# A change to a kernel

A Trainium2 kernel in raw Bass. Each change is traced through the code before it is run; then its result is given, and at the end why.

## The reference

~~~python
import numpy as np
import jax
import jax.numpy as jnp
def _softmax(x, axis=-1):
    return jax.nn.softmax(x, axis=axis)
def _gelu(x):
    return jax.nn.gelu(x, approximate=True)
def _silu(x):
    return jax.nn.silu(x)
def _sigmoid(x):
    return jax.nn.sigmoid(x)
def _layernorm(x, axis=-1, eps=1e-05):
    m = jnp.mean(x, axis=axis, keepdims=True)
    v = jnp.var(x, axis=axis, keepdims=True)
    return (x - m) / jnp.sqrt(v + eps)
def _scatter_add(tgt, idx, src, axis=0):
    return tgt.at[idx].add(src)
def _segment_sum(src, seg, n):
    return jax.ops.segment_sum(src, seg, n)
kernel_name = 'mk_rec_standalone_d1_rec_r8_120f6f'
def setup_inputs(seed: int=0):
    np.random.seed(seed)
    _w = jnp.asarray
    def _rec_inputs():
        import jax
        import jax.numpy as jnp
        _rk = jax.random.key(seed)
        r_x = -0.000611745 + 1.00059 * jax.random.normal(jax.random.fold_in(_rk, 1), (2048, 39, 16), jnp.float32)
        return r_x
    r_x = _rec_inputs()
    def _L0_rec_setup():
        import jax, jax.numpy as jnp
        import numpy as np
        key = jax.random.key(seed)
        k1, k2, k3 = jax.random.split(key, 3)
        B, M, D = (512, 39, 16)
        H = [128, 128]
        x = jax.random.normal(k1, (B, M, D), dtype=jnp.float32)
        W0 = jax.random.normal(k2, (1, M * M, H[0]), dtype=jnp.float32) * 0.05
        W1 = jax.random.normal(k3, (1, M * H[0], H[1]), dtype=jnp.float32) * 0.05
        return {'x': x, 'W0': W0, 'W1': W1}
    _L0_rec_all = _L0_rec_setup()
    _L0_rec_in = {k: v for k, v in _L0_rec_all.items() if k in ('W0', 'W1')}
    del _L0_rec_all
    return {'r_x': r_x, 'L0_rec_W0': _L0_rec_in['W0'], 'L0_rec_W1': _L0_rec_in['W1']}
def reference(r_x, L0_rec_W0, L0_rec_W1):
    import jax
    import jax.numpy as jnp
    def _L0_rec_ref(x, W0, W1):
        import jax, jax.numpy as jnp
        import numpy as np
        m = x.shape[1]
        x0 = x
        xk = x
        outs = []
        for W in (W0, W1):
            Hk = xk.shape[1]
            Hn = W.shape[-1]
            Wr = W.reshape(m, Hk, Hn)
            xk = jnp.einsum('bid,bjd,ijh->bhd', x0, xk, Wr)
            outs.append(xk)
        result = jnp.concatenate(outs, axis=1)
        return jnp.sum(result, axis=-1)
    y = _L0_rec_ref(r_x, L0_rec_W0, L0_rec_W1)
    return y
_drawn_inputs = setup_inputs
def setup_inputs(seed=0):
    import zlib
    import numpy as np
    out = dict(_drawn_inputs(seed))
    spreads = {}
    factors = {}
    for name, (base, spread) in spreads.items():
        noise = np.random.default_rng([zlib.crc32(name.encode()), seed]).standard_normal(out[name].shape)
        drawn = base * np.exp(spread * noise) if base else spread * noise
        out[name] = jnp.asarray(drawn.astype(out[name].dtype))
    for name, factor in factors.items():
        out[name] = (out[name] * factor).astype(out[name].dtype)
    return out
~~~

## The kernel

This version passes the check below. Lines that stand in the diff are not repeated here, as marked.

~~~python
from contextlib import ExitStack
import numpy as np
import concourse.bass as bass
from concourse import mybir
F32 = mybir.dt.float32
F32R = mybir.dt.float32r
ALU = mybir.AluOpType
COPY = mybir.ActivationFunctionType.Copy
SQUARE = mybir.ActivationFunctionType.Square
P = 128
B, M, D = 2048, 39, 16
H = 128
GC = 512
NG = B * D // GC
TILES = 7
FULL = TILES - 1
LEFT = range(18, 30)
LEFT_HI, LEFT_HI2, LEFT_LO = 0, M, 2 * M
NQ = GC // P
BQ = P // D
MI = M + 1
CB = 8
NB = CB * GC // D
# ... lines 24 to 38 stand in the diff
def pair_slots():
    left = set(LEFT)
    cap = [FULL * len(range(v, P, M)) for v in range(M)]
    own = {(i, i): i for i in range(M) if i not in left}
    for i in range(M):
        for s in range(1, (M + 1) // 2):
            j = (i + s) % M
            own[min(i, j), max(i, j)] = i
    count = [0] * M
    for v in own.values():
        count[v] += 1
    for v in range(M):
        while count[v] < cap[v]:
            back, queue, found = {v: None}, [v], None
            while queue and found is None:
                a = queue.pop(0)
                for u in range(M):
                    if u not in back and own[min(u, a), max(u, a)] == u:
                        back[u] = a
                        queue.append(u)
                        if count[u] > cap[u]:
                            found = u
                            break
            u = found
            while back[u] is not None:
                a = back[u]
                own[min(u, a), max(u, a)] = a
                u = a
            count[found] -= 1
            count[v] += 1
    assert count == cap
    free = {v: [(t, m) for t in range(FULL) for m in range(v, P, M)] for v in range(M)}
    slots = [(*free[v].pop(), v, i + j - v) for (i, j), v in sorted(own.items())]
# ... lines 72 to 92 stand in the diff
        x1 = sb("x1", [P, 2, GC])
        x1th = sb("x1th", [P, 2, NQ, H], F32R)
        x1tl = sb("x1tl", [P, 2, NQ, H], F32R)
        xdr = sb("xdr", [P, 2, NQ, MI])
        xdhl = sb("xdhl", [P, 2, NQ, 2, MI], F32R)
        xbd = sb("xbd", [P, 2, NQ, 2, BQ, MI], F32R)
        outs = sb("outs", [P, 2, NB])
        idn = sb("idn", [P, P])
        ring = ctx.enter_context(nc.psum_tensor("ring", [P, RING, GC], F32))
        acc = ctx.enter_context(nc.psum_tensor("acc", [P, 2, GC], F32))
# ... lines 103 to 109 stand in the diff
        ident_in = sem("ident_in")
        sel_ready = sem("sel_ready")
        w0_sum = sem("w0_sum")
        w0_high = sem("w0_high")
        w0_ready = sem("w0_ready")
        xbd_zero = sem("xbd_zero")
        w1_in = sem("w1_in")
        w1_high = sem("w1_high")
        w1_ready = sem("w1_ready")
# ... lines 119 to 130 stand in the diff
        main_done = sem("main_done")
        x1_ready = sem("x1_ready")
        turned = sem("turned")
        x1t_high = sem("x1t_high")
        x1t_low = sem("x1t_low")
        g_done = sem("g_done")
        g_high = sem("g_high")
        g_low = sem("g_low")
        fin_done = sem("fin_done")
        out1_ready = sem("out1_ready")
        out2_ready = sem("out2_ready")
# ... lines 142 to 161 stand in the diff
            n = t - back
            return (0, n) if n >= 0 else (-1, n + TILES)
        def g_at(gi, q):
            b0 = ((gi - 1) % CB) * (NB // CB) + q * BQ
            return slice(b0, b0 + BQ)
        def g_psum(q):
            return pg[:, q % 2, 0:BQ * MI].rearrange("p (b i) -> p i b", b=BQ)
        block = ctx.enter_context(nc.Block())
        @block.sync
# ... lines 171 to 176 stand in the diff
                n = min(NW, M - NW * p)
                if p:
                    sp.wait_ge(w1_ready, p)
                sp.dma_start(outs[:, :, :].rearrange("p a b -> p (a b)")[:, 0:n * H],
                             w1[:, NW * p * H:(NW * p + n) * H])\
                  .then_inc(w1_in if p < PIECES - 1 else outs_dma, 16)
            def blocks(g, gi, first):
# ... lines 184 to 191 stand in the diff
                    sp.dma_start(xbd[rows, s, :, :, b, :].rearrange("p q s i -> p (q s) i").bitcast(F32),
                                 xdhl[rows, s, :, :, :].rearrange("p q s i -> p (q s) i").bitcast(F32))\
                      .then_inc(xbd_in[s], 16)
            def send(c):
                sp.wait_ge(out1_ready, c + 1)
                sp.wait_ge(out2_ready, c + 1)
                sp.dma_start(out[c], outs[:, :, :]).then_inc(outs_dma, 16)
# ... lines 199 to 212 stand in the diff
                        for p in range(PPG * gi + 1, min(PPG * (gi + 1) + 1, PIECES)):
                            w1_load(p)
            load_x(0, 0)
# ... lines 216 to 221 stand in the diff
            load_x(0, 1)
            load_x(0, 2)
            w1_load(0)
            chunk(0, True, False)
            with sp.Fori(1, NCH - 1) as j:
                chunk(j, False, False)
            chunk(NCH - 1, False, True)
            send(NCH - 1)
# ... lines 230 to 278 stand in the diff
                    pe.wait_ge(x1t_low, g + 1)
                    pe.wait_ge(xbd_in[s], 16 * BQ * nth(j, gi, 2))
                    if after_final is not None:
                        pe.wait_ge(out2_ready, after_final)
                if not (fresh and q < 2):
                    pe.wait_ge(g_low, NQ * g + q - 1)
                o = pg[:, q % 2, 0:BQ * MI]
                xh = xbd[:, s, q, 0, :, :].rearrange("p b i -> p (b i)")
                xl = xbd[:, s, q, 1, :, :].rearrange("p b i -> p (b i)")
                nc.tensor.matmul(o, x1th[:, s, q, :], xh, start=True, stop=False)
                nc.tensor.matmul(o, x1th[:, s, q, :], xl, start=False, stop=False)
                nc.tensor.matmul(o, x1tl[:, s, q, :], xh, start=False, stop=True).then_inc(g_done, 1)
            def final(c):
                pe.wait_ge(g_low, CB * NQ * (c + 1))
                pe.wait_ge(w1_ready, PIECES)
                o = pg[:, 0, 0:NB]
                for i in range(M):
                    nc.tensor.matmul(o, w1h[:, i, :], gh[:, i, :], start=i == 0, stop=False)
                    nc.tensor.matmul(o, w1l[:, i, :], gh[:, i, :], start=False, stop=False)
                    last = nc.tensor.matmul(o, w1h[:, i, :], gl[:, i, :], start=False, stop=i == M - 1)
                last.then_inc(fin_done, 1)
            def chunk(j, first, last):
# ... lines 301 to 313 stand in the diff
                                       j if gi == 1 and not first else None)
# ... lines 315 to 329 stand in the diff
        @block.scalar
        def _(act):
            def high(g, gi, t, first):
                s = buf(gi, t)
                if not (first and gi == 0 and t < RING):
# ... lines 335 to 347 stand in the diff
            def x_split(j, gi, first):
# ... lines 349 to 355 stand in the diff
                act.wait_ge(xd_in[gi % 2], 16 * nth(j, gi, 2))
                if not first:
                    act.wait_ge(xbd_in[gi % 2], 16 * BQ * (nth(j, gi, 2) - 1))
                nc.scalar.activation(xdhl[:, gi % 2, :, 0, :], xdr[:, gi % 2, :, :], COPY).then_inc(xd_high, 1)
# ... lines 360 to 366 stand in the diff
                if q == 0 and freed is not None:
                    act.wait_ge(fin_done, freed)
                    act.wait_ge(out1_ready, freed)
                nc.scalar.activation(gh[:, :, g_at(gi + 1, q)], g_psum(q), COPY).then_inc(g_high, 1)
            def final_out(c):
                act.wait_ge(fin_done, c + 1)
                act.wait_ge(outs_dma, 16 * (c + 1))
                nc.scalar.activation(outs[:, 1, :], pg[:, 0, 0:NB], COPY).then_inc(out2_ready, 1)
            def w1_piece(p):
                n = min(NW, M - NW * p)
                if p < PIECES - 1:
                    act.wait_ge(w1_in, 16 * (p + 1))
                else:
                    act.wait_ge(outs_dma, 16)
                nc.scalar.activation(w1h[:, NW * p:NW * p + n, :],
                                     outs[:, :, :].rearrange("p a b -> p (a b)")[:, 0:n * H], COPY)\
                  .then_inc(w1_high, 1)
            def chunk(j, first, last):
                for gi in range(CB):
                    g = CB * j + gi
                    prev = not (first and gi == 0)
                    more = not (last and gi == CB - 1)
                    piece = PPG * gi if first else PIECES
# ... lines 390 to 406 stand in the diff
                        w1_piece(piece)
                    high(g, gi, 4, first)
                    high(g, gi, 5, first)
                    if prev:
                        g_high_part(g - 1, gi - 1, 0, j if gi == 1 and not first else None)
                        g_high_part(g - 1, gi - 1, 1, None)
                    if piece + 1 < PIECES:
                        w1_piece(piece + 1)
                    high(g, gi, 6, first)
                    if prev:
                        g_high_part(g - 1, gi - 1, 2, None)
            x_split(0, 0, True)
            xd_split(0, 0, True)
            act.wait_ge(consts_in, 48)
# ... lines 421 to 429 stand in the diff
            chunk(NCH - 1, False, True)
            g_high_part(NG - 2, CB - 2, 3, None)
            x1_out(NG - 1, CB - 1)
            turned_high(NG - 1, CB - 1)
            for q in range(NQ):
                g_high_part(NG - 1, CB - 1, q, None)
# ... lines 436 to 453 stand in the diff
                else:
                    nc.vector.tensor_tensor(fh[96:P, s, :], f[96:P, s, :], fh[96:P, s, :], ALU.subtract)\
                      .then_inc(low_dve, 1)
# ... lines 457 to 463 stand in the diff
                nc.vector.tensor_tensor(gl[:, :, g_at(gi + 1, q)], g_psum(q), gh[:, :, g_at(gi + 1, q)],
                                        ALU.subtract).then_inc(g_low, 1)
            def chunk(j, first, last):
# ... lines 467 to 503 stand in the diff
            with dve.Fori(1, NCH - 1) as j:
                chunk(j, False, False)
            chunk(NCH - 1, False, True)
            g_low_part(NG - 2, CB - 2, 3)
            turned_low(NG - 1, CB - 1)
            for q in range(NQ):
# ... lines 510 to 518 stand in the diff
                pool.wait_ge(x_high, g + 1)
                nc.gpsimd.tensor_tensor(xhl[LO_ROW:P, gi % 2, :], xs[LO_ROW:P, gi % XSB, :],
                                        xhl[LO_ROW:P, gi % 2, :], ALU.subtract).then_inc(x_low, 1)
            def xd_split(g, gi):
                pool.wait_ge(xd_high, g + 1)
                nc.gpsimd.tensor_tensor(xdhl[:, gi % 2, :, 1, :], xdr[:, gi % 2, :, :], xdhl[:, gi % 2, :, 0, :],
                                        ALU.subtract).then_inc(xd_low, 1)
            def w1_piece(p):
                n = min(NW, M - NW * p)
                pool.wait_ge(w1_high, p + 1)
                nc.gpsimd.tensor_tensor(w1l[:, NW * p:NW * p + n, :],
                                        outs[:, :, :].rearrange("p a b -> p (a b)")[:, 0:n * H]
                                        .rearrange("p (n h) -> p n h", h=H),
                                        w1h[:, NW * p:NW * p + n, :], ALU.subtract).then_inc(w1_ready, 1)
            def first_out(c):
                pool.wait_ge(g_low, CB * NQ * (c + 1))
                pool.wait_ge(outs_dma, 16 * (c + 1))
                nc.gpsimd.tensor_tensor(outs[:, 0, :], gh[:, M, :], gl[:, M, :], ALU.add)\
                  .then_inc(out1_ready, 1)
            def chunk(j, first, last):
                for gi in range(CB):
# ... lines 540 to 553 stand in the diff
                        first_out(j - 1)
# ... lines 555 to 566 stand in the diff
            chunk(NCH - 1, False, True)
            first_out(NCH - 1)
def kernel(r_x, L0_rec_W0, L0_rec_W1):
    import concourse.bacc as bacc
    from concourse.bass_utils import run_bass_kernel_spmd
    x = np.asarray(r_x)
    w0 = np.asarray(L0_rec_W0).reshape(M, M, H)
    w1 = np.asarray(L0_rec_W1).reshape(M, H, H)
    xt = x.transpose(1, 0, 2).reshape(M, NG, GC)
    xa = np.ascontiguousarray(xt[np.arange(P) % M].transpose(1, 0, 2))
# ... lines 577 to 597 stand in the diff
    out = nc.dram_tensor("out_dram", (NCH, P, 2, NB), F32, kind="ExternalOutput").ap()
    build(nc, *args, out)
    r = run_bass_kernel_spmd(nc, [{f"{n}_dram": a for n, a in arrays.items()}], core_ids=[0])
    got = r.results[0]["out_dram"]
    return np.ascontiguousarray(got.transpose(0, 3, 2, 1)).reshape(B, 2 * H)
~~~

## The check

Each version is built for the chip and then run in the instruction-level simulator with its race detector on. The run must end, and the outputs must be finite and agree with the reference within bounds. A version can fail by a data race, a semaphore race, a deadlock, NaN or inf, wrong values, a read of memory that it has not written, or a refusal by the build. The simulator fills memory that was never written with NaN and refuses most reads of bytes that still belong to an earlier tile. The race detector takes semaphore waits and drains, with what follows from them, as order. Queue order serves between TensorE's matmuls and transposes, except in the row-tile case below; on another engine it does not order a compute instruction's write after an earlier compute instruction's read, whatever the distance. It also counts as data races, when nothing orders them, two engines on one PSUM bank and 32-partition quadrant, reads included; two matmuls from different row tiles of one tiling mode into one bank and quadrant; and two Pool instructions in which different Q7 cores both read or both write the same 16 partitions, the cores being counted from each operand's start partition. A wait on an engine's compute instruction covers its earlier compute instructions. Most reads of SBUF or PSUM bytes last written under another tensor's name are refused, padding included.

## Change 1, to the kernel above

~~~diff
--- before.py
+++ after.py
@@ -24,15 +24,23 @@
 NCH = NG // CB
 LO_ROW = 64
 LO_AT = 2 * M
-POOL_LO = (0, 1, 3, 5)
-DVE_LO = (2, 4, 6)
+REP = (0, 2, 4)
+LOADED = (1, 3, 5)
+WHOLE = (1, 3)
+SPLIT = (0, 2, 4, 5)
+POOL_PROD = (1, 3)
+DVE_PROD = (0, 2, 4, 5)
+POOL_LOW = (2, 5)
+DVE_LOW = (0, 4, FULL)
+HIGHS = (*SPLIT, FULL)
+ORDER = (*HIGHS, *WHOLE)
+MAINS = [0, 1, 2, 3, None, 4, 5, FULL]
 NW = 4
 PIECES = -(-M // NW)
-FILLS = [("rep", t) for t in range(4)] + [("turn", 0)] + [("rep", t) for t in range(4, TILES)]
-STEPS = len(FILLS)
-POS = {f: k for k, f in enumerate(FILLS)}
+STEPS = len(MAINS)
+SLOT = {0: 0, 2: 1, "turn": 2, 4: 3}
+FILL_AT = {1: ("turn", 0), 2: (4, 0), 5: (0, 1), 7: (2, 1)}
 RING = 4
-AHEAD = 3
 G_AT = {4: (0, 1), 5: (2,), 6: (3,)}
 XSB = 4
 PPG = 2
@@ -72,21 +80,23 @@
     for i in LEFT:
         slots += [(FULL, r + i, i, i) for r in (LEFT_HI, LEFT_HI2, LEFT_LO)]
     return slots
-def build(nc, xa, xd, w0a, w0b, w1, sel, ident, out):
+def build(nc, xa, xb, xd, w0a, w0b, w1, sel, ident, out):
     with ExitStack() as ctx:
         def sb(name, shape, dt=F32):
             return ctx.enter_context(nc.sbuf_tensor(name, shape, dt))
         def sem(name):
             return ctx.enter_context(nc.semaphore(name))
-        w0h = sb("w0h", [P, TILES, H], F32R)
-        w0l = sb("w0l", [P, TILES, H], F32R)
-        selr = sb("selr", [P, TILES, P], F32R)
+        w0h = sb("w0h", [P, len(HIGHS), H], F32R)
+        w0l = sb("w0l", [P, len(HIGHS), H], F32R)
+        w0w = sb("w0w", [P, len(WHOLE), H])
+        selr = sb("selr", [P, len(REP), P], F32R)
         w1h = sb("w1h", [P, M, H], F32R)
         w1l = sb("w1l", [P, M, H], F32R)
         gh = sb("gh", [P, MI, NB], F32R)
         gl = sb("gl", [P, MI, NB], F32R)
         xs = sb("xs", [P, XSB, GC])
         xhl = sb("xhl", [P, 2, GC], F32R)
+        xr = sb("xr", [P, len(LOADED), GC])
         f = sb("f", [P, RING, GC])
         fh = sb("fh", [P, RING, GC], F32R)
         fl = sb("fl", [P, RING, GC], F32R)
@@ -103,7 +113,7 @@
         pg = ctx.enter_context(nc.psum_tensor("pg", [P, 2, GC], F32))
         f_flat = f[:, :, :].rearrange("p s c -> p (s c)")
         x1_flat = x1[:, :, :].rearrange("p s c -> p (s c)")
-        sel_raw = f_flat[:, 0:TILES * P]
+        sel_raw = f_flat[:, 0:len(REP) * P]
         w0a_raw = f_flat[:, 2 * GC:2 * GC + TILES * H]
         w0b_raw = x1_flat[:, 0:TILES * H]
         consts_in = sem("consts_in")
@@ -119,12 +129,14 @@
         xs_in = [sem(f"xs_in{n}") for n in range(XSB)]
         x_high = sem("x_high")
         x_low = sem("x_low")
+        xr_in = [sem(f"xr_in{n}") for n in range(len(LOADED))]
         xd_in = [sem("xd_in0"), sem("xd_in1")]
         xd_high = sem("xd_high")
         xd_low = sem("xd_low")
         xbd_in = [sem("xbd_in0"), sem("xbd_in1")]
         rep_done = sem("rep_done")
-        prod_done = sem("prod_done")
+        prod_dve = sem("prod_dve")
+        prod_pool = sem("prod_pool")
         high_done = sem("high_done")
         low_dve = sem("low_dve")
         low_pool = sem("low_pool")
@@ -142,20 +154,30 @@
         outs_dma = sem("outs_dma")
         def tile_n(g, t):
             return TILES * g + t + 1
-        def full_n(g, t):
-            return FULL * g + t + 1
+        def nth_of(tiles, g, t):
+            return len(tiles) * g + tiles.index(t) + 1
         def nth(j, gi, bufs):
             return CB // bufs * j + gi // bufs + 1
-        def wait_used(eng, g, t):
-            if t < FULL:
-                eng.wait_ge(prod_done, full_n(g, t))
+        def wait_product(eng, g, t):
+            if t in POOL_PROD:
+                eng.wait_ge(prod_pool, nth_of(POOL_PROD, g, t))
             else:
-                eng.wait_ge(high_done, tile_n(g, t))
+                eng.wait_ge(prod_dve, nth_of(DVE_PROD, g, t))
+        def wait_high(eng, g, t):
+            eng.wait_ge(high_done, nth_of(HIGHS, g, t))
         def wait_low(eng, g, t):
-            if t in POOL_LO:
-                eng.wait_ge(low_pool, len(POOL_LO) * g + POOL_LO.index(t) + 1)
+            if t in POOL_LOW:
+                eng.wait_ge(low_pool, nth_of(POOL_LOW, g, t))
             else:
-                eng.wait_ge(low_dve, len(DVE_LO) * g + DVE_LO.index(t) + 1)
+                eng.wait_ge(low_dve, nth_of(DVE_LOW, g, t))
+        def wait_f_free(eng, g, gi, t, first):
+            if not (first and gi == 0 and t < RING):
+                dg, dt = before(gi, t, RING)
+                if dt in WHOLE:
+                    eng.wait_ge(main_done, tile_n(g + dg, dt))
+                else:
+                    wait_high(eng, g + dg, dt)
+                    wait_low(eng, g + dg, dt)
         def buf(gi, t):
             return (TILES * gi + t) % RING
         def before(gi, t, back):
@@ -171,6 +193,8 @@
         def _(sp):
             def load_x(j, gi):
                 sp.dma_start(xs[:, gi % XSB, :], xa[CB * j + gi]).then_inc(xs_in[gi % XSB], 16)
+            def load_right(g, n):
+                sp.dma_start(xr[:, n, :], xb[g, n]).then_inc(xr_in[n], 16)
             def load_xd(j, gi):
                 sp.dma_start(xdr[:, gi % 2, :, :], xd[CB * j + gi]).then_inc(xd_in[gi % 2], 16)
             def w1_load(p):
@@ -184,8 +208,6 @@
                 sp.wait_ge(xd_low, g + 1)
                 if first:
                     sp.wait_ge(xbd_zero, 1)
-                else:
-                    sp.wait_ge(turned, g)
                 s = gi % 2
                 for b in range(BQ):
                     rows = slice(D * b, D * b + D)
@@ -199,14 +221,20 @@
             def chunk(j, first, last):
                 for gi in range(CB):
                     g = CB * j + gi
+                    if not (last and gi == CB - 1):
+                        for n in (0, 1):
+                            wait_product(sp, g, LOADED[n])
+                            load_right(g + 1, n)
+                    if not (first and gi == 0):
+                        sp.wait_ge(main_done, TILES * g)
                     if not (last and gi + XSB - 1 >= CB):
-                        if not (first and gi == 0):
-                            sp.wait_ge(prod_done, FULL * g)
-                            sp.wait_ge(x_low, g)
                         load_x(j, gi + XSB - 1)
                     blocks(g, gi, first and gi < 2)
                     if not (last and gi + 2 >= CB):
                         load_xd(j, gi + 2)
+                    if not (last and gi == CB - 1):
+                        wait_product(sp, g, LOADED[2])
+                        load_right(g + 1, 2)
                     if gi == 2 and not first:
                         send(j - 1)
                     if first:
@@ -216,6 +244,8 @@
             sp.dma_start(sel_raw, sel).then_inc(consts_in, 16)
             sp.dma_start(w0a_raw, w0a).then_inc(consts_in, 16)
             sp.dma_start(w0b_raw, w0b).then_inc(consts_in, 16)
+            for n in range(len(LOADED)):
+                load_right(0, n)
             load_xd(0, 0)
             load_xd(0, 1)
             sp.dma_start(idn[:, :], ident).then_inc(ident_in, 16)
@@ -230,49 +260,39 @@
             sp.wait_ge(outs_dma, 16 * (NCH + 1))
         @block.tensor
         def _(pe):
-            def fill_rep(g, gi, t, slot):
+            def fill_rep(g, gi, t, first):
+                if not (first and gi == 0):
+                    wait_product(pe, g - 1, t)
                 if t == 0:
-                    pe.wait_ge(x_high, g + 1)
                     pe.wait_ge(x_low, g + 1)
-                nc.tensor.matmul(ring[:, slot, :], selr[:, t, :], xhl[:, gi % 2, :],
+                nc.tensor.matmul(ring[:, SLOT[t], :], selr[:, REP.index(t), :], xhl[:, gi % 2, :],
                                  start=True, stop=True).then_inc(rep_done, 1)
-            def fill_turn(g, gi, slot):
+            def fill_turn(g, gi, fresh):
                 pe.wait_ge(x1_ready, g + 1)
+                if not fresh:
+                    pe.wait_ge(x1t_low, g)
                 for q in range(NQ):
-                    last = nc.tensor.transpose(ring[:, slot, q * H:(q + 1) * H],
+                    last = nc.tensor.transpose(ring[:, SLOT["turn"], q * H:(q + 1) * H],
                                                x1[:, gi % 2, q * P:(q + 1) * P], idn[:, :])
                 last.then_inc(turned, 1)
-            def fill(g, gi, k, first):
-                kind, t = FILLS[k]
-                if first and gi == 0 and kind == "turn":
-                    return
-                if k >= RING:
-                    wait_used(pe, g, FILLS[k - RING][1])
-                elif FILLS[k + STEPS - RING][0] == "rep":
-                    if not (first and gi == 0):
-                        wait_used(pe, g - 1, FILLS[k + STEPS - RING][1])
-                elif first and gi == 1:
-                    wait_used(pe, 0, FILLS[k][1])
-                elif not (first and gi == 0):
-                    pe.wait_ge(x1t_low, g - 1)
-                if kind == "rep":
-                    fill_rep(g, gi, t, k % RING)
-                else:
-                    fill_turn(g - 1, gi - 1, k % RING)
             def main(g, gi, t, fresh):
                 if t == 0 and not fresh:
                     pe.wait_ge(x1_ready, g - 1)
-                pe.wait_ge(high_done, tile_n(g, t))
+                s, o = buf(gi, t), acc[:, gi % 2, :]
+                if t in WHOLE:
+                    wait_product(pe, g, t)
+                    nc.tensor.matmul(o, w0w[:, WHOLE.index(t), :], f[:, s, :], start=False, stop=False)\
+                      .then_inc(main_done, 1)
+                    return
+                wait_high(pe, g, t)
                 wait_low(pe, g, t)
-                s, o = buf(gi, t), acc[:, gi % 2, :]
+                wh, wl = w0h[:, HIGHS.index(t), :], w0l[:, HIGHS.index(t), :]
                 if t < FULL:
-                    nc.tensor.matmul(o, w0h[:, t, :], fh[:, s, :], start=t == 0, stop=False)
-                    nc.tensor.matmul(o, w0l[:, t, :], fh[:, s, :], start=False, stop=False)
-                    nc.tensor.matmul(o, w0h[:, t, :], fl[:, s, :], start=False, stop=False)\
-                      .then_inc(main_done, 1)
+                    nc.tensor.matmul(o, wh, fh[:, s, :], start=t == 0, stop=False)
+                    nc.tensor.matmul(o, wl, fh[:, s, :], start=False, stop=False)
+                    nc.tensor.matmul(o, wh, fl[:, s, :], start=False, stop=False).then_inc(main_done, 1)
                 else:
-                    nc.tensor.matmul(o, w0l[:, t, :], fh[:, s, :], start=False, stop=True)\
-                      .then_inc(main_done, 1)
+                    nc.tensor.matmul(o, wl, fh[:, s, :], start=False, stop=True).then_inc(main_done, 1)
             def g_tile(j, g, gi, q, fresh, after_final):
                 s = gi % 2
                 if q == 0:
@@ -301,13 +321,15 @@
                 for gi in range(CB):
                     g = CB * j + gi
                     for k in range(STEPS):
-                        if k + AHEAD < STEPS:
-                            fill(g, gi, k + AHEAD, first)
-                        elif not (last and gi == CB - 1):
-                            fill(g + 1, gi + 1, k + AHEAD - STEPS, first)
-                        kind, t = FILLS[k]
-                        if kind == "rep":
-                            main(g, gi, t, first and gi < 2)
+                        if k in FILL_AT:
+                            what, ahead = FILL_AT[k]
+                            if what == "turn":
+                                if not (first and gi == 0):
+                                    fill_turn(g - 1, gi - 1, first and gi == 1)
+                            elif not (last and gi + ahead >= CB):
+                                fill_rep(g + ahead, gi + ahead, what, first)
+                        if MAINS[k] is not None:
+                            main(g, gi, MAINS[k], first and gi < 2)
                         if not (first and gi == 0):
                             for q in G_AT.get(k, ()):
                                 g_tile(j, g - 1, gi - 1, q, first and gi == 1,
@@ -315,15 +337,15 @@
                         if k == 0 and gi == 1 and not first:
                             final(j - 1)
             pe.wait_ge(sel_ready, 1)
-            for k in range(AHEAD):
-                fill(0, 0, k, True)
-            pe.wait_ge(w0_ready, 2)
+            fill_rep(0, 0, 0, True)
+            fill_rep(0, 0, 2, True)
+            pe.wait_ge(w0_ready, 3)
             pe.wait_ge(ident_in, 16)
             chunk(0, True, False)
             with pe.Fori(1, NCH - 1) as j:
                 chunk(j, False, False)
             chunk(NCH - 1, False, True)
-            fill_turn(NG - 1, CB - 1, POS["turn", 0] % RING)
+            fill_turn(NG - 1, CB - 1, False)
             for q in range(NQ):
                 g_tile(NCH - 1, NG - 1, CB - 1, q, False, None)
             final(NCH - 1)
@@ -335,13 +357,12 @@
                     dg, dt = before(gi, t, RING)
                     act.wait_ge(main_done, tile_n(g + dg, dt))
                 if t < FULL:
-                    act.wait_ge(prod_done, full_n(g, t))
+                    wait_product(act, g, t)
                     nc.scalar.activation(fh[:, s, :], f[:, s, :], COPY).then_inc(high_done, 1)
                 else:
-                    r = ring[:, POS["rep", t] % RING, :]
-                    act.wait_ge(rep_done, tile_n(g, t))
-                    nc.scalar.activation(f[96:P, s, :], r[96:P, :], SQUARE)
-                    nc.scalar.activation(fh[:, s, :], r, SQUARE).then_inc(high_done, 1)
+                    wait_f_free(act, g, gi, t, first)
+                    nc.scalar.activation(f[96:P, s, :], xs[96:P, gi % XSB, :], SQUARE)
+                    nc.scalar.activation(fh[:, s, :], xs[:, gi % XSB, :], SQUARE).then_inc(high_done, 1)
             def x1_out(g, gi):
                 act.wait_ge(main_done, tile_n(g, FULL))
                 nc.scalar.activation(x1[:, gi % 2, :], acc[:, gi % 2, :], COPY).then_inc(x1_ready, 1)
@@ -349,7 +370,7 @@
                 g = CB * j + gi
                 act.wait_ge(xs_in[gi % XSB], 16 * nth(j, gi, XSB))
                 if not first:
-                    act.wait_ge(rep_done, TILES * (g - 1))
+                    act.wait_ge(rep_done, len(REP) * (g - 1))
                 nc.scalar.activation(xhl[:, gi % 2, :], xs[:, gi % XSB, :], COPY).then_inc(x_high, 1)
             def xd_split(j, gi, first):
                 g = CB * j + gi
@@ -360,7 +381,7 @@
             def turned_high(g, gi):
                 act.wait_ge(turned, g + 1)
                 nc.scalar.activation(x1th[:, gi % 2, :, :],
-                                     ring[:, POS["turn", 0] % RING, :].rearrange("p (q h) -> p q h", h=H), COPY)\
+                                     ring[:, SLOT["turn"], :].rearrange("p (q h) -> p q h", h=H), COPY)\
                   .then_inc(x1t_high, 1)
             def g_high_part(g, gi, q, freed):
                 act.wait_ge(g_done, NQ * g + q + 1)
@@ -390,17 +411,15 @@
                     high(g, gi, 0, first)
                     if prev and not (first and gi == 1):
                         g_high_part(g - 2, gi - 2, 3, None)
-                    high(g, gi, 1, first)
+                    if more:
+                        x_split(j, gi + 1, first and gi == 0)
                     if prev:
                         x1_out(g - 1, gi - 1)
-                    if more:
-                        x_split(j, gi + 1, first and gi == 0)
                     high(g, gi, 2, first)
                     if gi == 1 and not first:
                         final_out(j - 1)
                     if more:
                         xd_split(j, gi + 1, first and gi == 0)
-                    high(g, gi, 3, first)
                     if prev:
                         turned_high(g - 1, gi - 1)
                     if piece < PIECES:
@@ -421,9 +440,10 @@
             nc.scalar.activation(selr[:, :, :], sel_raw.rearrange("p (t m) -> p t m", m=P), COPY)\
               .then_inc(sel_ready, 1)
             act.wait_ge(w0_sum, 1)
-            nc.scalar.activation(w0h[:, :, :], w0a_raw.rearrange("p (t h) -> p t h", h=H), COPY)\
+            n = len(HIGHS)
+            nc.scalar.activation(w0h[:, :, :], w0a_raw[:, 0:n * H].rearrange("p (t h) -> p t h", h=H), COPY)\
               .then_inc(w0_high, 1)
-            nc.scalar.activation(w0l[:, FULL, :], w0b_raw[:, FULL * H:TILES * H], COPY).then_inc(w0_high, 1)
+            nc.scalar.activation(w0l[:, n - 1, :], w0b_raw[:, (n - 1) * H:n * H], COPY).then_inc(w0_high, 1)
             chunk(0, True, False)
             with act.Fori(1, NCH - 1) as j:
                 chunk(j, False, False)
@@ -436,18 +456,20 @@
             final_out(NCH - 1)
         @block.vector
         def _(dve):
-            def product(g, gi, t, first):
-                s = buf(gi, t)
-                dve.wait_ge(rep_done, tile_n(g, t))
-                if not (first and gi == 0 and t < RING):
-                    dg, dt = before(gi, t, RING)
-                    dve.wait_ge(high_done, tile_n(g + dg, dt))
-                    wait_low(dve, g + dg, dt)
-                nc.vector.tensor_tensor(f[:, s, :], ring[:, POS["rep", t] % RING, :], xs[:, gi % XSB, :],
-                                        ALU.mult).then_inc(prod_done, 1)
+            def product(j, gi, t, first):
+                g = CB * j + gi
+                if t in REP:
+                    dve.wait_ge(rep_done, nth_of(REP, g, t))
+                    right = ring[:, SLOT[t], :]
+                else:
+                    dve.wait_ge(xr_in[LOADED.index(t)], 16 * (g + 1))
+                    right = xr[:, LOADED.index(t), :]
+                wait_f_free(dve, g, gi, t, first)
+                nc.vector.tensor_tensor(f[:, buf(gi, t), :], right, xs[:, gi % XSB, :], ALU.mult)\
+                  .then_inc(prod_dve, 1)
             def low(g, gi, t):
                 s = buf(gi, t)
-                dve.wait_ge(high_done, tile_n(g, t))
+                wait_high(dve, g, t)
                 if t < FULL:
                     nc.vector.tensor_tensor(fl[:, s, :], f[:, s, :], fh[:, s, :], ALU.subtract)\
                       .then_inc(low_dve, 1)
@@ -457,7 +479,7 @@
             def turned_low(g, gi):
                 dve.wait_ge(x1t_high, g + 1)
                 nc.vector.tensor_tensor(x1tl[:, gi % 2, :, :],
-                                        ring[:, POS["turn", 0] % RING, :].rearrange("p (q h) -> p q h", h=H),
+                                        ring[:, SLOT["turn"], :].rearrange("p (q h) -> p q h", h=H),
                                         x1th[:, gi % 2, :, :], ALU.subtract).then_inc(x1t_low, 1)
             def g_low_part(g, gi, q):
                 dve.wait_ge(g_high, NQ * g + q + 1)
@@ -467,37 +489,39 @@
                 for gi in range(CB):
                     g = CB * j + gi
                     prev = not (first and gi == 0)
-                    product(g, gi, 1, first)
+                    low(g, gi, 0)
                     if prev and not (first and gi == 1):
                         g_low_part(g - 2, gi - 2, 3)
-                    product(g, gi, 2, first)
-                    product(g, gi, 3, first)
-                    low(g, gi, 2)
-                    product(g, gi, 4, first)
+                    product(j, gi, 2, first)
                     if prev:
                         turned_low(g - 1, gi - 1)
+                    product(j, gi, 4, first)
                     low(g, gi, 4)
-                    product(g, gi, 5, first)
+                    product(j, gi, 5, first)
+                    if not (last and gi == CB - 1):
+                        product(j, gi + 1, 0, False)
                     if prev:
                         g_low_part(g - 1, gi - 1, 0)
                         g_low_part(g - 1, gi - 1, 1)
-                    if not (last and gi == CB - 1):
-                        product(g + 1, gi + 1, 0, first)
                     low(g, gi, 6)
                     if prev:
                         g_low_part(g - 1, gi - 1, 2)
             dve.wait_ge(consts_in, 48)
-            nc.vector.tensor_tensor(w0a_raw[:, 0:FULL * H], w0a_raw[:, 0:FULL * H], w0b_raw[:, 0:FULL * H],
+            n = len(SPLIT)
+            nc.vector.tensor_tensor(w0a_raw[:, 0:n * H], w0a_raw[:, 0:n * H], w0b_raw[:, 0:n * H],
                                     ALU.add).then_inc(w0_sum, 1)
+            nc.vector.tensor_tensor(w0w[:, :, :],
+                                    w0a_raw[:, (n + 1) * H:TILES * H].rearrange("p (t h) -> p t h", h=H),
+                                    w0b_raw[:, (n + 1) * H:TILES * H].rearrange("p (t h) -> p t h", h=H),
+                                    ALU.add).then_inc(w0_ready, 1)
             dve.wait_ge(w0_high, 2)
-            nc.vector.tensor_tensor(w0l[:, 0:FULL, :], w0a_raw[:, 0:FULL * H].rearrange("p (t h) -> p t h", h=H),
-                                    w0h[:, 0:FULL, :], ALU.subtract).then_inc(w0_ready, 1)
-            nc.vector.tensor_tensor(w0b_raw[:, FULL * H:TILES * H], w0b_raw[:, FULL * H:TILES * H],
-                                    w0l[:, FULL, :], ALU.subtract).then_inc(w0_sum, 1)
+            nc.vector.tensor_tensor(w0l[:, 0:n, :], w0a_raw[:, 0:n * H].rearrange("p (t h) -> p t h", h=H),
+                                    w0h[:, 0:n, :], ALU.subtract).then_inc(w0_ready, 1)
+            last = w0b_raw[:, n * H:(n + 1) * H]
+            nc.vector.tensor_tensor(last, last, w0l[:, n, :], ALU.subtract).then_inc(w0_sum, 1)
             dve.wait_ge(w0_sum, 2)
-            nc.vector.tensor_tensor(w0l[:, FULL, :], w0b_raw[:, FULL * H:TILES * H], w0h[:, FULL, :],
-                                    ALU.add).then_inc(w0_ready, 1)
-            dve.wait_ge(w0_ready, 2)
+            nc.vector.tensor_tensor(w0l[:, n, :], last, w0h[:, n, :], ALU.add).then_inc(w0_ready, 1)
+            dve.wait_ge(w0_ready, 3)
             dve.wait_ge(sel_ready, 1)
             product(0, 0, 0, True)
             chunk(0, True, False)
@@ -510,9 +534,16 @@
                 g_low_part(NG - 1, CB - 1, q)
         @block.gpsimd
         def _(pool):
+            def product(j, gi, t, first):
+                g = CB * j + gi
+                pool.wait_ge(xr_in[LOADED.index(t)], 16 * (g + 1))
+                pool.wait_ge(xs_in[gi % XSB], 16 * nth(j, gi, XSB))
+                wait_f_free(pool, g, gi, t, first)
+                nc.gpsimd.tensor_tensor(f[:, buf(gi, t), :], xr[:, LOADED.index(t), :], xs[:, gi % XSB, :],
+                                        ALU.mult).then_inc(prod_pool, 1)
             def low(g, gi, t):
                 s = buf(gi, t)
-                pool.wait_ge(high_done, tile_n(g, t))
+                wait_high(pool, g, t)
                 nc.gpsimd.tensor_tensor(fl[:, s, :], f[:, s, :], fh[:, s, :], ALU.subtract)\
                   .then_inc(low_pool, 1)
             def x_split(g, gi):
@@ -540,14 +571,14 @@
                     g = CB * j + gi
                     more = not (last and gi == CB - 1)
                     piece = PPG * gi if first else PIECES
-                    low(g, gi, 0)
-                    low(g, gi, 1)
                     if more:
-                        pool.wait_ge(low_pool, len(POOL_LO) * g + 2)
+                        pool.wait_ge(prod_pool, len(POOL_PROD) * g + 1)
                         x_split(g + 1, gi + 1)
                         pool.wait_ge(x_low, g + 2)
+                    product(j, gi, 3, first)
+                    low(g, gi, 2)
+                    if more:
                         xd_split(g + 1, gi + 1)
-                    low(g, gi, 3)
                     if piece < PIECES:
                         w1_piece(piece)
                     if gi == 1 and not first:
@@ -555,12 +586,17 @@
                     low(g, gi, 5)
                     if piece + 1 < PIECES:
                         w1_piece(piece + 1)
+                    if more:
+                        product(j, gi + 1, 1, False)
             nc.gpsimd.memset(xbd[:, :, :, :, :, :].rearrange("p u q s b i -> p (u q s b i)").bitcast(F32), 0.0)\
               .then_inc(xbd_zero, 1)
             pool.wait_ge(xbd_zero, 1)
             x_split(0, 0)
             pool.wait_ge(x_low, 1)
             xd_split(0, 0)
+            pool.wait_ge(w0_ready, 3)
+            pool.wait_ge(sel_ready, 1)
+            product(0, 0, 1, True)
             chunk(0, True, False)
             with pool.Fori(1, NCH - 1) as j:
                 chunk(j, False, False)
@@ -577,21 +613,26 @@
     xo = np.ones((B * D, MI), x.dtype)
     xo[:, 0:M] = x.transpose(0, 2, 1).reshape(B * D, M)
     xd = np.ascontiguousarray(xo.reshape(NG, NQ, P, MI).transpose(0, 2, 1, 3))
+    right = np.zeros((FULL, P), np.int64)
     w0a = np.zeros((P, TILES, H), w0.dtype)
     w0b = np.zeros((P, TILES, H), w0.dtype)
-    sel = np.zeros((P, TILES, P), np.float32)
+    sel = np.zeros((P, len(REP), P), np.float32)
     for t, m, i, j in pair_slots():
         if t < FULL or not LEFT_HI2 <= m < LEFT_LO:
-            w0a[m, t] = w0[i, j]
+            w0a[m, ORDER.index(t)] = w0[i, j]
         if i != j or (t == FULL and LEFT_HI2 <= m < LEFT_LO):
-            w0b[m, t] = w0[j, i]
-        sel[j, t, m] = 1.0
-        sel[LO_AT + j, t, m] = 1.0
+            w0b[m, ORDER.index(t)] = w0[j, i]
+        if t < FULL:
+            right[t, m] = j
+        if t in REP:
+            sel[j, REP.index(t), m] = 1.0
+            sel[LO_AT + j, REP.index(t), m] = 1.0
+    xb = np.ascontiguousarray(xt[right[list(LOADED)]].transpose(2, 0, 1, 3))
     arrays = {
-        "xa": xa, "xd": xd,
+        "xa": xa, "xb": xb, "xd": xd,
         "w0a": w0a.reshape(P, TILES * H), "w0b": w0b.reshape(P, TILES * H),
         "w1": np.ascontiguousarray(w1.transpose(1, 0, 2)).reshape(P, M * H),
-        "sel": sel.reshape(P, TILES * P), "ident": np.eye(P, dtype=np.float32),
+        "sel": sel.reshape(P, len(REP) * P), "ident": np.eye(P, dtype=np.float32),
     }
     nc = bacc.Bacc("TRN2", target_bir_lowering=False, num_devices=1)
     args = [nc.dram_tensor(f"{n}_dram", a.shape, F32, kind="ExternalInput").ap() for n, a in arrays.items()]
~~~

### Trace

1. Hunks in order.
 - Constants: REP, LOADED, WHOLE, SPLIT, MAINS, SLOT and FILL_AT replace FILLS, POS and AHEAD.
 - SBUF: w0h/w0l shrink to 5 tiles, selr to 3; w0w and xr are new. sel_raw becomes 384 columns.
 - Semaphores: xr_in[3]; prod_done splits into prod_dve and prod_pool. Helpers wait_product, wait_high, wait_low and wait_f_free.
 - SP: load_right; `sp.wait_ge(turned, g)` and the prod_done/x_low waits go, `main_done` 7g comes.
 - PE: three replicated tiles, one turn slot, fp32 mains for tiles 1 and 3.
 - ScalarE: no high for 1 and 3; tile 6 squares xs.
 - VectorE: products 0, 2, 4, 5, lows 0, 4, 6, w0w. Pool: products 1, 3, lows 2, 5.
 - Host: xb, reordered weights, smaller sel.

2. Space. Bytes per partition: w0h 2560, w0l 2560, w0w 1024, selr 1536, w1h and w1l 39936, gh and gl 81920, xs 8192, xhl 4096, xr 6144, f/fh/fl 24576, x1/x1th/x1tl 12288, xdr 1280, xdhl 2560, xbd 20480, outs 2048, idn 512. The sum is 211712. The Trainium skill's SBUF page gives 224 − 16 = about 208 KiB. It fits with about 1,100 to spare; growth is 3072. PSUM is 4 + 2 + 2 = 8 banks.

3. Do the counts follow issue order?
 - rep_done: 0, 2 before the loop, then 4 at k=2, next 0 at k=5, next 2 at k=7. That is 0,2,4 per group, matching `nth_of(REP, g, t)`.
 - prod_dve: 0, then 2,4,5, next 0. prod_pool: 1, then 3, next 1. high_done: 0,2,4,5,6. low_dve: 0,4,6. low_pool: 2,5. main_done: 0 to 6.
 All agree with their tuples.

4. Constants aliasing f and x1. ORDER is (0,2,4,5,6,1,3), so w0h takes columns 0..5H and w0w takes 5H..7H. VectorE sums 0..4H, w0_sum 1, then ScalarE copies both pieces, w0_high 2; VectorE waits 2 before subtracting. The in-place write of `last` follows ScalarE's read, and the final add waits `w0_sum` 2. w0_ready reaches 3 only at the end. Could Pool's product 3 overwrite slot 3 while w0a is read? Pool waits w0_ready 3 and sel_ready 1 before its products. VectorE waits the same before slot 0. x1 is first written after main 6 of group 0, and PE waited w0_ready 3. No early overwrite.

5. f slots, (7g+t)%4. Product 0 follows tile 3 of g−1, a WHOLE tile, so it waits main_done. Product 1 follows 4, 2 follows 5, 3 follows 6, 4 follows 0, 5 follows 1 (main_done), square 6 follows 2. For split predecessors both high and low are awaited, which are all readers of f; VectorE's own earlier read is covered by low_dve. For fh, `act.wait_ge(main_done, tile_n(g + dg, dt))` covers the n−4 main and earlier ones. fl is written only after that high. Group 0 tiles 0..3 are fresh; tile 4 waits high 0 and low 0, both issued earlier. At gi=7 the call with gi+1=8 gives buf 56%4=0 and xs slot 0, the same as the next chunk's gi=0.

6. xs reuse. load_x at g writes the slot of g−1. Does main_done 7g cover every reader? Main 6 follows high 6, so the squares are done; mains 1 and 3 follow Pool's products; mains 0, 2, 4, 5 follow the others; the fills waited x_low g. Yes. Does product 5 see loaded xs, waiting only xr_in of the load semaphores? VectorE's product 2 of the same group waited rep_done, which goes back through x_low and x_high to xs_in. Pool waits xs_in itself; ScalarE's x_split did.

7. Removed `turned` wait. blocks(g) rewrites xbd[g%2], read by g_tile(g−2). Those run at PE k=4,5,6 of iteration g−1; main 6 runs at k=7. The new `sp.wait_ge(TILES * g)` form on main_done is met by that main 6, and the Trainium skill's tensor page says MATMULs complete in program order. At g=2 the count is 14, while g_tile(0) ran in iteration 1. The write is ordered.

8. xr and ring. load_right(g+1, n) waits product(g, LOADED[n]), its only reader; product waits 16(g+1). Ring slots 0, 1, 3 wait the previous group's product; slot 2 waits x1t_low g, after ScalarE's and VectorE's reads. xhl is rewritten after rep_done 3(g−1), all fills two groups back.

9. Pool cores. x_split starts at partition 64, so its cores differ from those of full-width instructions. Before it, `prod_pool` 2g+1 waits on the last Pool instruction, product 1; after it, x_low g+2 is awaited before product 3. At the start it sits between xbd_zero and x_low 1. Without `more` there is no split. The neighbours are separated, and the Pool operands are all in SBUF.

10. Deadlock, middle group g.
 - PE k=0 needs high 0 and low 0. High 0 needs product 0, issued on VectorE in g−1 after fill 0 (k=5) and main 3 (k=3), ahead of low 6.
 - k=1 turn needs x1_out(g−1), after x_split(g+1), which needs rep_done 3g, met by fill 4 at k=2 of g−1, and an xs load from SP iteration g−2.
 - k=2 fill 4 precedes main 2, which needs Pool low 2 after product 3; product 3 needs only high and low 6 of g−1.
 - k=4 g_tile(g−1) needs blocks(g−1), which wait main_done 7(g−1).
 - k=5 fill 0 needs x_low g+2, raised at Pool's start; then main 4, then g_tile 2, which needs g_low 0, after VectorE's next product 0. Fill 0 comes first, so no cycle.
 - k=7: low 6 waits high 6, behind g_high 0 and 1, whose tiles ran at k=4.

11. First and last chunks. SP issues w1_load(1) after product 5 of group 0. That product needs high 4, behind w1_piece(0) only; w1_piece(1) stands after high 5. At gi=1, final(j−1) needs g_low of 8j−1 part 3, issued right after low 0, whose high needs no final. The last chunk issues neither loads nor fills beyond group 63. No circular wait.

12. Values. xa row m is x[m%39], so squaring xs for tile 6 gives x[i]² at rows i, 39+i and 78+i; other rows have zero weights. xb is (NG, 3, P, GC), indexed xb[g, n], and right[t, m]=j. WHOLE weights are w0a+w0b in fp32 against fp32 f, inside the open acc group with start=False; tile 0 still starts and 6 stops. The argument order matches build's signature. w0w and xr are fully written under their own names before reads.

13. Weighing: no fault found. The riskiest new access is the blocks DMA into xbd with its wait removed, closed by the main_done wait at 7g, since main 6 follows g_tile(g−2) on PE. The residual doubts are the margin of about 1,100 bytes and the lines left out. The forecast is a pass.

Verdict before the run: it passes the check (chance of passing: 83 in 100).

### Result

The version passed the check.

## Why change 1 passed

A near version failed with a data race:

~~~text
RaceCondition: Serialization hazard (Pool instruction with Q7 core 4 reading SBUF partitions 64-79 then Pool instruction with Q7 core 0 reading SBUF partitions 64-79): the earlier instruction is Pool instruction #17 and engine Pool is only synchronized with Pool instructions through #16 when the current instruction issues; two Q7 cores both reading, or both writing, the same 16 SBUF partitions at the same time can corrupt data and hang the Pool engine (seen on trn2 hardware). Make the Pool engine wait for the earlier instruction's completion before it issues the current one.
Earlier instruction:
[cut]
~~~

From that version to this one:

~~~diff
--- before.py
+++ after.py
@@ -585,8 +585,8 @@
                         first_out(j - 1)
                     low(g, gi, 5)
+                    if piece + 1 < PIECES:
+                        w1_piece(piece + 1)
                     if more:
                         product(j, gi + 1, 1, False)
-                    if piece + 1 < PIECES:
-                        w1_piece(piece + 1)
             nc.gpsimd.memset(xbd[:, :, :, :, :, :].rearrange("p u q s b i -> p (u q s b i)").bitcast(F32), 0.0)\
               .then_inc(xbd_zero, 1)
~~~

The easiest place to break was the Pool queue before the split of the next group. That subtract starts at `LO_ROW` = 64, so its core 0 handles partitions 64-79, while a full-width Pool instruction handles them with core 4. Pool program order does not order different Q7 cores, as the Trainium skill's GPSIMD page states; the message adds that two cores both reading the same 16 partitions is itself a hazard.

The line that keeps it right is `pool.wait_ge(prod_pool, len(POOL_PROD) * g + 1)`. Product 1 of group g is the (2g+1)-th product. In this version `product(j, gi + 1, 1, False)` is the last Pool instruction of the preceding trip, and the check lets a wait cover an engine's earlier instructions, so everything before the split is covered.

In the near version `w1_piece(piece + 1)` followed that product. In the first chunk, gi 0 to 4 (pieces 1, 3, 5, 7, 9 of 10), the wait then stopped one instruction short: #17 was outstanding, with synchronization only through #16. The printed part of the message does not name the operations, but the lines that differ only move `w1_piece`, and `x_split` is the only Pool instruction that starts at partition 64: the pair is a `w1_piece` subtract and the following `x_split`, core 4 then core 0 on partitions 64-79.

The trace in hindsight. The forecast was right. Step 9 decided it: it names `prod_pool` 2g+1 as a wait "on the last Pool instruction, product 1", which is exactly what the near version lost. Step 13 nevertheless ranked the `xbd` DMA as the riskiest access; the near run points to the Pool order instead.

False: step 10, "product 3 needs only high and low 6 of g−1". The code also makes it wait for `xr_in[1]` at 16(g+1) and for `xs_in`. Both loads are issued earlier on SP, so the conclusion stands.

The sum of 211712 recounts, against about 208 KiB, and the pass settles the doubt about the margin as well as the left-out-lines doubt of step 13 for the simulator run; the chip is not run.

To carry over. When Pool work is reordered around an instruction that starts at partition 64, check that the semaphore awaited before it belongs to the last full-width Pool instruction issued, including conditional ones such as the first chunk's weight pieces.
